# A change to a kernel

A Trainium2 kernel in raw Bass. Each change is traced through the code before it is run; then its result is given, and at the end why.

## The inputs

The reference program's inputs, by name, type and shape:

~~~text
L0_attn_a_x: float32 [2, 1024, 128]
L0_attn_a_time_maa_x: float32 [1, 1, 128]
L0_attn_a_time_maa_w: float32 [1, 1, 128]
L0_attn_a_time_maa_k: float32 [1, 1, 128]
L0_attn_a_time_maa_v: float32 [1, 1, 128]
L0_attn_a_time_maa_r: float32 [1, 1, 128]
L0_attn_a_maa_w1: float32 [128, 128]
L0_attn_a_maa_w2: float32 [4, 32, 128]
L0_attn_a_decay_w1: float32 [128, 64]
L0_attn_a_decay_w2: float32 [64, 128]
L0_attn_a_time_decay: float32 [1, 1, 128]
L0_attn_a_time_faaaa: float32 [1, 16, 1, 1, 8]
L0_attn_a_Wr: float32 [128, 128]
L0_attn_a_Wk: float32 [128, 128]
L0_attn_a_Wv: float32 [128, 128]
L0_attn_a_Wo: float32 [128, 128]
L0_attn_a_ln_g: float32 [128]
L0_attn_a_ln_b: float32 [128]
L0_attn_b_w_qkv: float32 [3072, 128]
L0_attn_b_w_out: float32 [128, 1024]
L0_attn_b_b_out: float32 [128]
L0_ffn_gate_w: float32 [128, 32]
L0_ffn_shared_gate_w: float32 [128, 256]
L0_ffn_shared_up_w: float32 [128, 256]
L0_ffn_shared_down_w: float32 [256, 128]
L0_ffn_routed_gate_w: float32 [32, 128, 256]
L0_ffn_routed_up_w: float32 [32, 128, 256]
L0_ffn_routed_down_w: float32 [32, 256, 128]
~~~

## The kernel

This version passes the check below. Parts that the changes do not touch are left out, as marked.

~~~python
from contextlib import ExitStack
import concourse.bass as bass
from concourse import mybir
F32 = mybir.dt.float32
BF16 = mybir.dt.bfloat16
I32 = mybir.dt.int32
U32 = mybir.dt.uint32
ALU = mybir.AluOpType
ACT = mybir.ActivationFunctionType
AX = mybir.AxisListType.X
P = 128
C = 128
BATCH = 2
SEQ = 1024
TOK = BATCH * SEQ
TILES = TOK // P
CHUNK = 512
CT = CHUNK // P
STEPS = TOK // CHUNK
HALVES = SEQ // CHUNK
EPS = 1e-5
ARENA = 23808
BACK_AT = ARENA - TOK
# ... lines 24 to 28 left out
D_B = 64
PAIRS = HEADS_B * D_B // P
LEVELS = 5
QK = 3 * CHUNK
TILES_B = QK // P
EXPERTS = 32
INNER = 256
WROW = 2 * INNER + INNER // P * C
SLOT_ROWS = 32
SLOTS = 96
SIDE = P // SLOT_ROWS
# ... lines 40 to 43 left out
CONST = {}
# ... lines 45 to 63 left out
def hybrid_block(nc, w, out):
    with ExitStack() as ctx:
# ... lines 66 to 69 left out
        psum = ctx.enter_context(nc.psum_tensor("psum", [P, 8 * 512], F32))
        bank = [psum[:, i * 512:i * 512 + 512] for i in range(8)]
        experts = sb("experts", [P, EXPERTS * WROW])
        x_tok = sb("x_tok", [P, TOK])
        const = sb("const", [P, CONST["pick"][0]])
# ... lines 75 to 88 left out
        used = [0]
        def carve(n):
            at = used[0]
            used[0] += n
            assert used[0] <= ARENA, used[0]
            return arena[:, at:at + n]
        def constant(name):
            at, width = CONST[name]
            return const[:, at:at + width]
        ident = constant("ident")
# ... lines 99 to 105 left out
        dve_chain, act_chain, pool_chain = sem("dve_chain"), sem("act_chain"), sem("pool_chain")
        ln_var, ln_rstd = sem("ln_var"), sem("ln_rstd")
# ... lines 108 to 112 left out
        def norm_first(dve, chain, src, centred, square):
# ... lines 114 to 117 left out
            dve.tensor_scalar(var, var, 1.0 / C, EPS, ALU.mult, ALU.add).then_inc(ln_var, 1)
        def norm_last(dve, centred, target, n):
            dve.wait_ge(ln_rstd, n + 1)
# ... lines 121 to 125 left out
        def norm_power(pool, n, var=var, rstd=rstd):
            pool.wait_ge(ln_var, n + 1)
            pool.tensor_tensor(rstd, var, constant("half")[:, 0:CT], ALU.pow).then_inc(ln_rstd, 1)
# ... lines 129 to 142 left out
        F_ROWS_AT, F_SMALL_AT = used[0], ARENA - 400
# ... lines 144 to 160 left out
        def after(eng, signal, count):
            if count > 0:
                eng.wait_ge(signal, count)
        def turned(columns):
            return columns.rearrange("p (h q j) -> p j q h", q=2, j=4)
        def a_pe(pe):
            def turn_x(c):
                pe.wait_ge(s["xn"], c + 1)
                pe.wait_ge(s["rows"], 1)
                after(pe, s["xs"], c)
                after(pe, s["yn_copied"], c - 3)
                for t in range(CT):
                    i = pe.transpose(XT_BANK[:, t * P:t * P + P], a_xn[:, t * C:t * C + C], ident)
                i.then_inc(s["xt"], 1)
# ... lines 175 to 232 left out
            def add_diagonal(c):
                pe.wait_ge(s["dv"], c + 1)
                pe.matmul(YB[:, :], ident, a_diag, start=False, stop=False).then_inc(s["dvacc"], 1)
# ... lines 236 to 278 left out
            def keep_busy(c, n):
                after(pe, s["y"], c)
                for _ in range(n):
                    pe.matmul(YB[:, :], ident, wrkvo, start=True, stop=True)
# ... lines 283 to 332 left out
        def a_act(act):
            chain = Chain(act, act_chain)
            def norm_x(c):
                act.wait_ge(s["shift"], c + 1)
                after(act, s["xt"], c)
                for t in range(CT):
                    i = act.activation(a_xn[:, t * C:t * C + C], x_tok[:, c * CHUNK + t * C:c * CHUNK + t * C + C],
                                       ACT.Identity, scale=a_rstd[0][c][:, t:t + 1], bias=a_shift[0][c][:, t:t + 1])
                i.then_inc(s["xn"], 1)
            def copy_x(c):
                x = a_x[c % 2]
                act.wait_ge(s["xt"], c + 1)
                after(act, s["proj"], 3 * (c - 1))
                after(act, s["xx"], c - 1)
                after(act, s["xs"], c)
                if c % HALVES:
                    act.activation(x[:, 0:1], a_x[0][:, CHUNK:CHUNK + 1], ACT.Copy)
                act.activation(x[:, 1:CHUNK + 1], XT_BANK[:, :], ACT.Copy).then_inc(s["xs"], 1)
# ... lines 351 to 371 left out
            def projected(c, n):
# ... lines 373 to 381 left out
                act.activation((a_v, a_k, a_r)[n][c % 2], WIDE[n][:, :], ACT.Copy).then_inc(s["rkv"], 1)
            def copy_diagonal(c):
                act.wait_ge(s["diag_in"], c + 1)
                after(act, s["dvacc"], c)
                act.activation(a_diag, OB[:, :], ACT.Copy).then_inc(s["diag"], 1)
            def copy_y(c):
# ... lines 388 to 390 left out
                act.activation(a_y, YB[:, :], ACT.Copy).then_inc(s["y"], 1)
# ... lines 392 to 406 left out
            act.activation(w1_before, w1, ACT.Copy, scale=maa_x).then_inc(s["mixers"], 1)
# ... lines 408 to 418 left out
            act.activation(a_decay[:, 0:1], OB[:, 0:1], ACT.Copy, scale=1.0 / N_A).then_inc(s["decay_mean"], 1)
            act.wait_ge(s["decay_mean"], 1)
            act.wait_ge(s["rows_in"], 1)
            act.activation(a_rows, XT_BANK[:, 0:2 * P], ACT.Copy).then_inc(s["rows"], 1)
# ... lines 423 to 471 left out
        def a_pool(pool):
            def power(which, c, seen):
                pool.wait_ge(s[("var", "var_y")[which]], seen)
                pool.tensor_tensor(a_rstd[which][c], a_stats[which][c][:, 1:2 * CT:2], constant("half")[:, 0:CT], ALU.pow)\
                    .then_inc(s[("rstd", "rstd_y")[which]], 1)
            def difference(c):
# ... lines 478 to 481 left out
                pool.tensor_tensor(a_xx, x[:, 0:CHUNK], x[:, 1:CHUNK + 1], ALU.subtract).then_inc(s["xx"], 1)
            def mixed(c, f):
                pool.wait_ge(s["shifted"], 2 * c + f - 1)
                pool.wait_ge(s["xx"], c + 1)
                pool.tensor_tensor(a_t[f], a_t[f], a_xx, ALU.mult).then_inc(s["tv"], 1)
            def products(c):
                pool.wait_ge(s["rkv"], 3 * c + 3)
                after(pool, s["diag_in"], c)
                pool.tensor_tensor(a_ruk, a_r[c % 2], a_k[c % 2], ALU.mult).then_inc(s["ruk"], 1)
            def weigh(c, m):
                pool.wait_ge(s["state"], N_A * c + m + 1)
                after(pool, s["picked"], 2 * c + (m >= HALF))
                pool.tensor_tensor(a_g[m % HALF], a_r[c % 2], a_state[:, m, 0:CHUNK], ALU.mult).then_inc(s["g"], 1)
            def diagonal(c):
                pool.wait_ge(s["diag"], c + 1)
                pool.tensor_tensor(a_diag, a_diag, a_v[c % 2], ALU.mult).then_inc(s["dv"], 1)
            pool.memset(a_spread, 0.0).then_inc(s["heads"], 1)
            pool.wait_ge(s["mixers"], 1)
            pool.tensor_tensor(w1_now, w1, w1_before, ALU.subtract).then_inc(s["mixers"], 1)
# ... lines 501 to 536 left out
        def a_dve(dve):
            chain = Chain(dve, dve_chain)
            def statistics(which, c):
                src = x_tok[:, c * CHUNK:c * CHUNK + CHUNK] if which == 0 else XT_BANK
                if which:
                    dve.wait_ge(s["yt"], c + 1)
                for t in range(CT):
                    i = dve.bn_stats(a_bn[:, 6 * t:6 * t + 6], src[:, t * C:t * C + C])
                chain(i)
                for t in range(CT):
                    i = dve.bn_aggr(a_stats[which][c][:, 2 * t:2 * t + 2], a_bn[:, 6 * t:6 * t + 6])
                chain(i)
                var = a_stats[which][c][:, 1:2 * CT:2]
                dve.tensor_scalar(var, var, EPS, None, ALU.add).then_inc(s[("var", "var_y")[which]], 1)
            def shift(which, c, seen):
                dve.wait_ge(s[("rstd", "rstd_y")[which]], seen)
                dve.scalar_tensor_tensor(a_shift[which][c], a_stats[which][c][:, 0:2 * CT:2], -1.0, a_rstd[which][c],
                                         ALU.mult, ALU.mult).then_inc(s[("shift", "shift_y")[which]], 1)
# ... lines 555 to 568 left out
            def key_value(c, m):
# ... lines 570 to 573 left out
                dve.tensor_tensor(a_kv[m % HALF], a_k[c % 2], WIDE[m % HALF][:, :], ALU.mult).then_inc(s["kv"], 1)
            def scan(c, m):
# ... lines 576 to 578 left out
                dve.tensor_tensor_scan(a_state[:, m, 1:CHUNK + 1], DECAYS[:, :], a_kv[m % HALF], a_state[:, m, 0:1],
                                       ALU.mult, ALU.add).then_inc(s["state"], 1)
            def add_output(c):
                dve.wait_ge(s["o"], c + 1)
                chunk = x_tok[:, c * CHUNK:c * CHUNK + CHUNK]
                dve.tensor_tensor(chunk, chunk, OB[:, :], ALU.add).then_inc(s["added"], 1)
# ... lines 585 to 606 left out
            dve.tensor_scalar(spare[:, :], spare[:, :], place_col[:, 0:1], None, ALU.add).then_inc(ids, 1)
# ... lines 608 to 656 left out
        used[0] = 0
# ... lines 658 to 663 left out
        used[0] = F_ROWS_AT
# ... lines 665 to 669 left out
        f_to = sb("to", [P, RUNS], U32)
# ... lines 671 to 678 left out
        used[0] = F_SMALL_AT
# ... lines 680 to 684 left out
        LN_F, LN_B = [0, 2 * STEPS], STEPS
        signals = ("ids shift xn xt xt_copied logits best scored scaled counts rank placed slot_col slot_row rows shared gated h y_shared down "
                   "gx_t gxt gu sg sh sh_t sht y y_copied to w_act w_dve").split()
        t = {n: sem("f_" + n) for n in signals}
        PER = {n: RUNS for n in signals}
        PER.update({n: STEPS for n in "shift xn xt xt_copied logits best scored scaled y_shared down".split()})
        PER.update({n: 1 for n in "ids counts rank placed slot_col slot_row rows".split()})
        PER.update(shared=4 * STEPS, gated=2 * STEPS, h=2 * STEPS)
# ... lines 693 to 698 left out
        def front_bank(c):
            return bank[2 + c % 2]
        def part_of(col, c, width=CT):
            return col[:, c * width:c * width + width]
        def front_statistics(dve, chain, c):
            for i in range(CT):
                ins = dve.bn_stats(f_bn[:, 6 * i:6 * i + 6], x_tok[:, c * CHUNK + i * C:c * CHUNK + i * C + C])
# ... lines 706 to 710 left out
            dve.tensor_scalar(var, var, EPS, None, ALU.add).then_inc(ln_var, 1)
        def front_power(pool, k, c):
            norm_power(pool, c + LN_F[k], f_stats[c][:, 1:2 * CT:2], f_rstd[c])
        def front_shift(dve, k, c):
            dve.wait_ge(ln_rstd, LN_F[k] + c + 1)
            dve.scalar_tensor_tensor(f_shift[c], f_stats[c][:, 0:2 * CT:2], -1.0, f_rstd[c], ALU.mult, ALU.mult)\
               .then_inc(t["shift"], 1)
        def front_norm(act, k, c):
            front_done(act, k, "shift", c + 1)
            for i in range(CT):
                ins = act.activation(f_xs[:, c * CT + i, 0:C], x_tok[:, c * CHUNK + i * C:c * CHUNK + i * C + C],
                                     ACT.Identity, scale=f_rstd[c][:, i:i + 1], bias=f_shift[c][:, i:i + 1])
            ins.then_inc(t["xn"], 1)
        def front_turn(pe, k, c):
            front_done(pe, k, "xn", c + 1)
            front_done(pe, k, "best", c - 1)
            for i in range(CT):
                mm = pe.transpose(front_bank(c)[:, i * P:i * P + P], f_xs[:, c * CT + i, 0:C], ident)
            mm.then_inc(t["xt"], 1)
        def front_copy(act, k, c):
            front_done(act, k, "xt", c + 1)
            act.activation(f_xt[:, c * CHUNK:c * CHUNK + CHUNK], front_bank(c)[:, :], ACT.Copy).then_inc(t["xt_copied"], 1)
        def front_logits(pe, k, c):
            front_done(pe, k, "xt_copied", c + 1)
            for i in range(CT):
                mm = pe.matmul(front_bank(c)[:, i * EXPERTS:i * EXPERTS + EXPERTS],
                               f_xt[:, c * CHUNK + i * P:c * CHUNK + i * P + P], gate_w[:, :], start=True, stop=True)
            mm.then_inc(t["logits"], 1)
        def route(dve, chain, k, c):
# ... lines 740 to 747 left out
            chain(dve.tensor_tensor(key, is_best, falling, ALU.mult))
# ... lines 749 to 756 left out
        def front_scale(pool, k, c):
# ... lines 758 to 760 left out
            pool.tensor_tensor(rows, rows, part_of(f_score, c).unsqueeze(2).to_broadcast([P, CT, C]), ALU.mult)\
                .then_inc(t["scaled"], 1)
        def row_ids(dve):
            dve.tensor_scalar(f_xs[:, :, C], constant("tile_start"), place_col[:, 0:1], None, ALU.add).then_inc(t["ids"], 1)
        def f_pe(pe, k):
# ... lines 766 to 782 left out
            pe.matmul(bank[1][:, :], ones_bf, f_one_hot[:, :], start=True, stop=True).then_inc(t["counts"], 1)
            pe.matmul(bank[0][:, :], later_bf, f_one_hot[:, :], start=True, stop=True).then_inc(t["rank"], 1)
            def shared_in(c):
                done(pe, "h", 2 * c)
                for n in (0, 2, 1, 3):
                    pe.matmul(bank[2 + n][:, :], shared_up[:, n * P:n * P + P], f_xt[:, c * CHUNK:c * CHUNK + CHUNK],
                              start=True, stop=True).then_inc(t["shared"], 1)
            def shared_out(c):
                done(pe, "h", 2 * c + 2)
                done(pe, "down", c)
                for i in range(CT):
                    for half in range(2):
                        mm = pe.matmul(bank[6][:, i * C:i * C + C], f_h[half][:, i * P:i * P + P],
                                       shared_down[:, half * C:half * C + C], start=(half == 0), stop=(half == 1))
                mm.then_inc(t["y_shared"], 1)
            for c in range(STEPS):
                shared_in(c)
                if c == 0:
                    done(pe, "slot_col", 1)
                    pe.matmul(bank[7][0:1, 0:P], f_slot_col, ident, start=True, stop=True).then_inc(t["slot_row"], 1)
# ... lines 803 to 810 left out
            def side_weights(s, at, n):
                return (experts[:, bass.ds(expert_at[s] + at, n)], f_w_act[s % 5][:, at:at + n],
                        f_w_dve[s % 5][:, at:at + n], f_w[s % 6][:, at:at + n])
            def turn_in(s):
                pe.wait_ge(slot_in[s % 8], 16 * (RUNS // 8 * k + s // 8 + 1))
                pe.transpose(bank[s % 2][:, 0:P], f_gx[s % 8][:, 0:C], ident).then_inc(t["gx_t"], 1)
            def gate_up(s):
# ... lines 818 to 821 left out
                for j, weights in enumerate(side_weights(s, 0, 2 * INNER)):
                    rows = slice(SLOT_ROWS * j, SLOT_ROWS * j + SLOT_ROWS)
                    mm = pe.matmul(bank[2 + s % 2][rows, :], f_gxt[s % 2][:, rows], weights, start=True, stop=True)
                mm.then_inc(t["gu"], 1)
            def turn_h(s):
                done(pe, "sh", s + 1)
                for half in range(2):
                    part = slice(half * P, half * P + P)
                    mm = pe.transpose(bank[4 + s % 2][:, part], f_sh[s % 2][:, part], ident)
                mm.then_inc(t["sh_t"], 1)
            def down(s):
                done(pe, "sht", s + 1)
                done(pe, "y_copied", s - 1)
                for half in range(2):
                    for j, weights in enumerate(side_weights(s, 2 * INNER + half * C, C)):
                        rows = slice(half * P + SLOT_ROWS * j, half * P + SLOT_ROWS * j + SLOT_ROWS)
                        mm = pe.matmul(bank[6 + s % 2][SLOT_ROWS * j:SLOT_ROWS * j + SLOT_ROWS, 0:C], f_sht[s % 2][:, rows],
                                       weights, start=(half == 0), stop=(half == 1))
                mm.then_inc(t["y"], 1)
# ... lines 841 to 851 left out
        def f_act(act, k):
# ... lines 853 to 874 left out
            for c in range(STEPS):
                for n in range(2):
                    done(act, "shared", 4 * c + 2 * n + 1)
                    done(act, "h", 2 * (c - 1) + n + 1)
                    act.activation(f_gated[n], bank[2 + n][:, :], ACT.Silu).then_inc(t["gated"], 1)
            def copy_in(s):
                done(act, "gx_t", s + 1)
                done(act, "gu", s - 1)
                act.activation(f_gxt[s % 2], bank[s % 2][:, 0:P], ACT.Copy).then_inc(t["gxt"], 1)
            def gate(s):
                done(act, "gu", s + 1)
                done(act, "sh", s - 1)
                act.activation(f_sg[s % 2], bank[2 + s % 2][:, 0:INNER], ACT.Silu).then_inc(t["sg"], 1)
            def copy_y(s):
                done(act, "y", s + 1)
                after(act, returned[s % 4], 16 * (RUNS // 4 * k + s // 4))
                act.activation(f_gy[s % 4], bank[6 + s % 2][:, 0:C], ACT.Copy).then_inc(t["y_copied"], 1)
            def copy_weights(s):
                done(act, "y", s - 4)
                at = act.value_load(f_slot_at[0:1, SIDE * s + 1:SIDE * s + 2], min_val=0, max_val=(EXPERTS - 1) * WROW)
                act.activation(f_w_act[s % 5], experts[:, bass.ds(at, WROW)], ACT.Copy).then_inc(t["w_act"], 1)
# ... lines 896 to 908 left out
        def f_dve(dve, chain, k):
# ... lines 910 to 934 left out
            chain(dve.tensor_tensor_scan(f_upto, constant("tile_reset"), bank[1][:, :], 0.0, ALU.mult, ALU.add))
            chain(dve.tensor_scalar(f_tiles, by(f_upto)[:, :, TILES - 1], SLOT_ROWS / 2 - 0.5, 1.0 / SLOT_ROWS,
                                    ALU.add, ALU.mult))
            chain(dve.tensor_scalar(f_tiles, f_tiles, ROUNDER, None, ALU.add))
            chain(dve.tensor_scalar(f_tiles, f_tiles, ROUNDER, None, ALU.subtract))
            chain(dve.tensor_tensor_scan(f_upto_slot, f_ones, f_tiles, 0.0, ALU.mult, ALU.add))
            chain(dve.tensor_tensor(f_first, f_upto_slot, f_tiles, ALU.subtract))
            chain(dve.tensor_scalar(f_first, f_first, float(SLOT_ROWS), None, ALU.mult))
            done(dve, "rank", 1)
            chain(dve.tensor_tensor(f_place, f_upto, bank[0][:, :], ALU.add))
            chain(dve.tensor_tensor(by(f_place), by(f_place), spread(f_first), ALU.add))
            chain(dve.tensor_tensor(f_place, f_place, f_one_hot[:, :], ALU.mult))
            chain(dve.reduce_sum(f_place_row, f_place.rearrange("p (e i) -> p i e", e=EXPERTS), AX))
            dve.tensor_copy(f_row[:, :], f_place_row).then_inc(t["placed"], 1)
            def product_shared(c):
                done(dve, "y_shared", c)
                for n in range(2):
                    done(dve, "shared", 4 * c + 2 * n + 2)
                    done(dve, "gated", 2 * c + n + 1)
                    dve.tensor_tensor(f_h[n], f_gated[n], bank[4 + n][:, :], ALU.mult).then_inc(t["h"], 1)
            def add_shared(c):
                chunk = x_tok[:, c * CHUNK:c * CHUNK + CHUNK]
                done(dve, "y_shared", c + 1)
                dve.tensor_tensor(chunk, chunk, bank[6][:, :], ALU.add).then_inc(t["down"], 1)
# ... lines 959 to 963 left out
            chain(dve.tensor_scalar(f_slot_row[0:1, :], bank[7][0:1, 0:SLOTS], float(WROW), None, ALU.mult))
# ... lines 965 to 969 left out
            def product(s):
                done(dve, "sg", s + 1)
                done(dve, "sh_t", s - 1)
                dve.tensor_tensor(f_sh[s % 2], f_sg[s % 2], bank[2 + s % 2][:, INNER:2 * INNER], ALU.mult)\
                   .then_inc(t["sh"], 1)
            def copy_h(s):
                done(dve, "sh_t", s + 1)
                done(dve, "y", s - 1)
                dve.tensor_copy(f_sht[s % 2], bank[4 + s % 2][:, 0:INNER]).then_inc(t["sht"], 1)
            def copy_weights(s):
                done(dve, "y", s - 4)
                at = dve.value_load(f_slot_at[0:1, SIDE * s + 2:SIDE * s + 3], min_val=0, max_val=(EXPERTS - 1) * WROW)
                dve.tensor_copy(f_w_dve[s % 5], experts[:, bass.ds(at, WROW)]).then_inc(t["w_dve"], 1)
# ... lines 983 to 994 left out
        def add_experts(dve, k, c):
            dve.wait_ge(gathered[c], 16 * (k + 1))
            part = slice(c * CHUNK, c * CHUNK + CHUNK)
            return dve.tensor_tensor(x_tok[:, part], x_tok[:, part], f_back[:, part], ALU.add)
        def f_pool(pool, k):
# ... lines 1000 to 1020 left out
            def address(s):
                pool.wait_ge(slot_in[s % 8], 16 * (RUNS // 8 * k + s // 8 + 1))
                pool.tensor_copy(f_to[:, s:s + 1], f_gx[s % 8][:, C:ROW]).then_inc(t["to"], 1)
            for s in range(2):
                address(s)
            for s in range(RUNS):
                if s + 2 < RUNS:
                    address(s + 2)
                done(pool, "to", s + 1)
# ... lines 1030 to 1032 left out
        def f_sp(sp, k):
# ... lines 1034 to 1036 left out
            def weights(s):
                done(sp, "y", s - 5)
                at = sp.value_load(f_slot_at[0:1, SIDE * s + 3:SIDE * s + 4], min_val=0, max_val=(EXPERTS - 1) * WROW)
                sp.dma_start(f_w[s % 6], w["experts"][:, bass.ds(at, WROW)]).then_inc(w_slot[s % 6], 16)
            def fetch(s):
                done(sp, "gx_t", s - 7)
                done(sp, "to", s - 7)
                sp.dma_start(f_gx[s % 8], sorted_x[k][s * P:s * P + P, :]).then_inc(slot_in[s % 8], 16)
            done(sp, "rows", 1)
            for s in range(6):
                if s % 2 == 0:
                    done(sp, "down", s // 2)
                weights(s)
            sp.wait_ge(scattered, 16 * TILES * (k + 1))
# ... lines 1051 to 1056 left out
            for j in range(4):
                sp.wait_ge(returned[j], 16 * (RUNS // 4) * (k + 1))
            for c in range(STEPS):
                sp.dma_start(tiles_of(f_back[:, c * CHUNK:c * CHUNK + CHUNK]),
                             y_tok[c * CHUNK:c * CHUNK + CHUNK].rearrange("(i p) c -> p i c", p=P)).then_inc(gathered[c], 16)
        used[0] = 0
        b_x = carve(TOK)
        b_odd, b_even = carve(TOK // 2), carve(TOK // 2)
        b_q, b_k = carve(QK), carve(QK)
        b_v = [carve(TILES_B * P).rearrange("p (i d) -> p i d", d=P) for _ in range(2)]
        b_s = carve(QK)
        b_max = carve(2 * TILES_B)
        b_e = [carve(QK) for _ in range(2)]
        b_y, b_zt, b_rec, b_yn = carve(SEQ), carve(SEQ), carve(SEQ), carve(SEQ)
        b_rz = carve(SEQ // 32)
        b_w, b_wo = [carve(3 * P) for _ in range(2)], [carve(C) for _ in range(2)]
        b_bias = carve(C)
        b_ones = carve(D_B)
# ... lines 1075 to 1087 stand in the diff
        w_in, wo_in, bias_in = [sem(f"b_w_in{r}") for r in range(2)], [sem(f"b_wo_in{r}") for r in range(2)], sem("b_bias_in")
        UNITS = BATCH * PAIRS
        IN = 8
        filled = []
# ... lines 1092 to 1103 stand in the diff
            a = a[:, 0:2 * CHUNK] if part == FINE else a[:, 2 * CHUNK:QK]
            return a.rearrange("p (h i k) -> p h i k", h=2, k=D_B)
        def qk_block(a, i, r):
            return a[:, i * P + r * 64:i * P + r * 64 + 64]
        def half_columns(a, c):
            b, r = c // HALVES, c % HALVES
            return a[:, b * SEQ:b * SEQ + SEQ].rearrange("p (i r k) -> p i r k", r=2, k=64)[:, :, r, :]
# ... lines 1111 to 1117 stand in the diff
                dst = dst[:, 0:2].rearrange("p i r (g k) -> p i r g k", k=16)
                return [(dst[:, :, r], pairs[:, r, :, :, side]) for r in range(2)]
            if level < 4:
                pairs = half.rearrange("p r (g two k) -> p r g two k", two=2, k=16)
                to = dst[:, level, :, 0:64] if level == 2 else dst[:, 3, :, 0:32]
                return [(to.rearrange("p r (g k) -> p r g k", k=16), pairs[:, :, :, side])]
            if level == 4:
                return [(dst[:, 3, :, 32:48], half[:, :, 16 * side:16 * side + 16])]
            return [(dst[:, 3, 1, 48:64], half[:, side, :])]
        def pooled_up_to(level, b):
            return (LEVELS + 1) * b + level + 1
        def places(r, i):
# ... lines 1130 to 1134 left out
                         [:, first:first + 4, 16:32, span - 1])]
            found = [(slice(0, 32), lambda a: a.rearrange("p (g c s) -> p g c s", c=32, s=8)[:, :, 16:32, 7]),
                     (slice(32, 48), lambda a: a[:, 256 + 15:512:16])]
            if r == 1:
                found.append((slice(48, 64), lambda a: a[:, 31:512:32]))
            return found
        def last_place(r, i, cols):
            return i == TILES_B - 1 and cols.stop == (48, 64)[r]
# ... lines 1143 to 1158 stand in the diff
                b, j = n // PAIRS, 2 * which + part
                x = b_x[:, b * SEQ + part * CHUNK:b * SEQ + part * CHUNK + CHUNK]
                if j == 0:
                    pe.wait_ge(w_in[n % 2], 16 * (n // 2) + 16)
                bank_free("in", n, j)
                pe.matmul(ring("in", n, j)[:, :], b_w[n % 2][:, which * P:which * P + P], x, start=True, stop=True)\
                  .then_inc(h["proj"], 1)
            def project_last(n):
                at = n // PAIRS * CHUNK + 3 * P
                bank_free("in", n, 4)
                for which, x in enumerate((b_odd, b_even)):
                    mm = pe.matmul(ring("in", n, 4)[:, which * P:which * P + P], b_w[n % 2][:, which * P:which * P + P],
                                   x[:, at:at + P], start=True, stop=True)
                mm.then_inc(h["proj"], 1)
            def values(n):
                b = n // PAIRS
                for i in range(TILES_B):
                    if i % 4 == 0:
                        bank_free("in", n, 5 + i // 4)
                    x = b_x[:, b * SEQ + i * P:b * SEQ + i * P + P] if i < 8 else \
                        b_even[:, b * CHUNK + (i - 8) * P:b * CHUNK + (i - 8) * P + P]
                    mm = pe.matmul(ring("in", n, 5 + i // 4)[:, i % 4 * P:i % 4 * P + P], x, b_w[n % 2][:, 2 * P:3 * P],
                                   start=True, stop=True)
                    if i % 4 == 3:
                        mm.then_inc(h["proj"], 1)
            def scores(n, part):
# ... lines 1185 to 1194 left out
                for i in range(part.start, part.stop):
                    for r in range(2):
                        for head in range(2):
                            rows = slice(head * D_B, head * D_B + D_B)
                            at = (i - part.start) * 64
                            mm = pe.matmul(S[head][64 * r:64 * r + 64, at:at + 64], qk_block(b_q, i, r)[rows],
                                           qk_block(b_k, i, r)[rows], start=False, stop=(i == part.stop - 1))
                mm.then_inc(h["scored"], 1)
            def weighted(n, part):
# ... lines 1204 to 1209 left out
                for i in range(part.start, part.stop):
                    for head in range(2):
                        for r in range(2):
                            rows, out = slice(64 * r, 64 * r + 64), slice(64 * head, 64 * head + 64)
                            for cols, place in places(r, i):
                                pe.matmul(place(Y[r][out]), b_v[n % 2][rows, i, out], e[rows, head, i - part.start, cols],
                                          start=(i == 0), stop=last_place(r, i, cols))
                if not rough:
                    after(pe, h["z_out"], n)
                    for head in range(2):
                        for r in range(2):
                            rows, out = slice(64 * r, 64 * r + 64), slice(64 * head, 64 * head + 64)
                            mm = pe.matmul(Z[r][out], b_ones[rows], b_e[n % 2][rows, head * CHUNK:head * CHUNK + CHUNK],
                                           start=True, stop=False)
                else:
                    for i in range(part.start, part.stop):
                        for head in range(2):
                            for r in range(2):
                                rows, out = slice(64 * r, 64 * r + 64), slice(64 * head, 64 * head + 64)
                                for cols, place in places(r, i):
                                    mm = pe.matmul(place(Z[r][out]), b_ones[rows], e[rows, head, i - part.start, cols],
                                                   start=False, stop=last_place(r, i, cols))
                mm.then_inc(h["summed"], 1)
            def project_out(n):
                pe.wait_ge(h["normed"], n + 1)
                pe.wait_ge(wo_in[n % 2], 16 * (n // 2) + 16)
                for i in range(SEQ // P):
                    if i % 4 == 0:
                        bank_free("out", n, i // 4)
                    mm = pe.matmul(ring("out", n, i // 4)[:, i % 4 * C:i % 4 * C + C], b_yn[:, i * P:i * P + P],
# ... lines 1240 to 1253 stand in the diff
            pe.wait_ge(h["packed_odd"], 1)
            project_last(0)
            values(0)
            for n in range(UNITS + 1):
                new, now, old = n + 1 < UNITS, n < UNITS, n >= 1
                if n + 1 == PAIRS:
                    pe.wait_ge(h["x"], STEPS)
                    pe.wait_ge(h["packed"], 2)
                    pe.wait_ge(h["packed_odd"], 2)
                if n == 0:
                    pe.wait_ge(h["ready"], 1)
                if new:
                    project(n + 1, 0, 0)
                    project(n + 1, 0, 1)
                    project(n + 1, 1, 0)
                    project(n + 1, 1, 1)
                if now:
                    scores(n, ROUGH)
                if new:
# ... lines 1273 to 1278 stand in the diff
                    project_out(n - 1)
                if now:
                    weighted(n, ROUGH)
                if new:
# ... lines 1283 to 1296 stand in the diff
                    act.wait_ge(h["pooled"], pooled_up_to(level, b))
                    for to, part in packed(level, 1, b_odd, b):
                        i = act.activation(to, part, ACT.Copy, scale=0.25 ** level)
                i.then_inc(h["packed_odd"], 1)
            def drain(n, j):
                act.wait_ge(h["proj"], IN * n + j + 1)
                src = ring("in", n, j)
                if j < 4:
# ... lines 1305 to 1307 left out
                    act.activation((b_q, b_k)[which][:, part * CHUNK:part * CHUNK + CHUNK], src, ACT.Copy,
                                   scale=(D_B ** -0.5, 1.0)[which]).then_inc(h["drained"], 1)
                elif j == 4:
                    after(act, h["scored"], 2 * n)
                    act.activation(b_q[:, QK - P:QK], src[:, 0:P], ACT.Copy, scale=D_B ** -0.5)
                    act.activation(b_k[:, QK - P:QK], src[:, P:2 * P], ACT.Copy).then_inc(h["drained"], 1)
                else:
                    after(act, h["summed"], 2 * (n - 1) - 1 if j < 7 else 2 * (n - 1))
                    act.activation(b_v[n % 2][:, 4 * (j - 5):4 * (j - 5) + 4, :], src.rearrange("p (i d) -> p i d", d=P),
                                   ACT.Copy).then_inc(h["drained"], 1)
# ... lines 1318 to 1321 left out
                    act.activation(e, e, ACT.Exp).then_inc(h["expd"], 1)
                else:
                    e = chunk_of(b_e[n % 2], part)
                    for tiles, scale in ((slice(0, 2), 0.25), (slice(2, 3), 0.0625), (slice(3, 4), 1.0)):
                        i = act.activation(e[:, :, tiles, :], e[:, :, tiles, :], ACT.Exp, scale=scale)
                    i.then_inc(h["expd"], 1)
            def copy_y(n):
# ... lines 1329 to 1348 stand in the diff
                    copy_y(n - 1)
                if new:
                    for j in range(4):
                        drain(n + 1, j)
                if now:
                    exponents(n, FINE)
                if new:
                    for j in range(4, 7):
                        drain(n + 1, j)
                if now:
# ... lines 1359 to 1364 stand in the diff
                for t in range(CT):
                    i = dve.bn_stats(b_bn[:, 6 * t:6 * t + 6], x_tok[:, c * CHUNK + t * C:c * CHUNK + t * C + C])
                chain(i)
                for t in range(CT):
                    i = dve.bn_aggr(b_stats[c][:, 2 * t:2 * t + 2], b_bn[:, 6 * t:6 * t + 6])
# ... lines 1370 to 1375 stand in the diff
                   .then_inc(h["shift"], 1)
# ... lines 1377 to 1390 stand in the diff
                x3 = x_tok[:, :].rearrange("p (i c) -> p i c", c=C)
                chain(dve.tensor_tensor(x3, x3, b_bias.unsqueeze(1).to_broadcast([P, TILES, C]), ALU.add))
            def soften(n, part):
                rough = part == ROUGH
                count = part.stop - part.start
                s4 = chunk_of(b_s, part)
                top = (b_max[:, 0:16] if part == FINE else b_max[:, 16:24]).rearrange("p (h i) -> p h i", h=2)
# ... lines 1398 to 1400 left out
                dve.tensor_tensor(s4, src, top.unsqueeze(3).to_broadcast([P, 2, count, 64]), ALU.subtract)\
# ... lines 1402 to 1406 left out
            def divide(n):
                dve.wait_ge(h["summed"], 2 * n + 2)
                dve.transpose(b_zt, psum[:, 6 * 512:8 * 512]).then_inc(h["z_out"], 1)
                dve.wait_ge(h["z_out"], n + 1)
                chain(dve.tensor_scalar(b_rz, b_zt[:, 0:SEQ:32], 1e-8, None, ALU.add))
                chain(dve.reciprocal(b_rz, b_rz))
                after(dve, h["normed"], n)
                dve.transpose(b_rec, b_rz.unsqueeze(2).to_broadcast([P, SEQ // 32, 32])).then_inc(h["divided"], 1)
                dve.wait_ge(h["divided"], n + 1)
            def gather_out(n):
                for j in range(2):
                    dve.wait_ge(h["o"], 2 * n + j + 1)
                    at = n // PAIRS * SEQ + j * CHUNK
                    part = slice(at, at + CHUNK)
                    dve.tensor_tensor(x_tok[:, part], x_tok[:, part], ring("out", n, j)[:, :], ALU.add)\
                       .then_inc(h["acc"], 1)
            def coarsen(n):
                for which, a in enumerate((b_q, b_k)):
# ... lines 1425 to 1430 left out
                    for r in range(2):
                        block = fine[:, :, r, 32 * side:32 * side + 32]
                        two = block.rearrange("p (i g) (k two) -> p i g k two", i=2, two=2)
                        dve.tensor_tensor(rough[:, 0:2, r].rearrange("p i (g k) -> p i g k", k=16),
                                          two[:, :, :, :, 0], two[:, :, :, :, 1], ALU.add)
                        four = fine[:, side::2, r].rearrange("p g (k four) -> p g k four", four=4)
                        i = dve.reduce_sum(rough[:, 2, r].rearrange("p (g k) -> p g k", k=16), four, AX)
# ... lines 1438 to 1487 stand in the diff
                pool.tensor_tensor(b_yn, b_y, b_rec, ALU.mult).then_inc(h["normed"], 1)
        def b_sp(sp):
            def weights_in(n):
                sp.dma_start(b_w[n % 2].rearrange("p (n c) -> p n c", c=P), w["w_qkv"][n % PAIRS])\
# ... lines 1492 to 1498 stand in the diff
                out_weights_in(n)
            for n in range(2, UNITS + 1):
                if n < UNITS:
                    sp.wait_ge(h["proj"], IN * (n - 2) + IN)
                    weights_in(n)
                if n >= 3:
                    sp.wait_ge(h["o"], 2 * (n - 3) + 2)
# ... lines 1506 to 1508 left out
        loads = [(const[:, :], w["constants"][:, 0:CONST["pick"][0]]), (vectors[:, :], w["vectors"]),
# ... lines 1510 to 1515 left out
        for m in range(N_A):
            rows = slice(32 * (m % 4) + 16 * (m // 4), 32 * (m % 4) + 16 * (m // 4) + HEADS_A)
            turned_loads.append((wo_turned[rows, :], w["wrkvo"][:, 3 * C:4 * C].rearrange("(h m) c -> m h c", m=N_A)[m]))
            turned_loads.append((ln_turned[rows, :], w["vectors"][:, 7:9].rearrange("(h m) c -> m h c", m=N_A)[m]))
# ... lines 1520 to 1522 left out
        def _(sp):
            sp.dma_start(tiles_of(x_tok[:, :]), w["x"].rearrange("i p c -> p i c")).then_inc(loaded_x, 16)
            for dst, src in loads:
                sp.dma_start(dst, src).then_inc(loaded, 16)
            for dst, src in turned_loads:
                sp.dma_start(dst, src).then_inc(loaded_turned, 16)
            for dst, src in later:
                sp.dma_start(dst, src).then_inc(loaded_later, 16)
            for i in range(EXPERT_LOADS):
                part = slice(i * EXPERTS * WROW // EXPERT_LOADS, (i + 1) * EXPERTS * WROW // EXPERT_LOADS)
                sp.dma_start(experts[:, part], w["experts"][:, part]).then_inc(loaded_experts, 16)
            sp.wait_ge(zero_row, 1)
            sp.wait_ge(ids, 2)
            for k in range(2):
                empty = sorted_x[k].rearrange("(s p) c -> p s c", p=P)
                sp.dma_start(empty[:, :, 0:C], zeros[:, :].unsqueeze(1).to_broadcast([P, RUNS, C])).then_inc(zeroed, 16)
                sp.wait_ge(zeroed, 32 * k + 16)
                sp.dma_start(empty[:, :, C], spare[:, :], allow_slow_non_contiguous=True).then_inc(zeroed, 16)
            f_sp(sp, 0)
            b_sp(sp)
            f_sp(sp, 1)
            for c in range(STEPS):
                sp.wait_ge(final, c + 1)
                sp.dma_start(out[c * CT:c * CT + CT].rearrange("i p c -> p i c"),
                             tiles_of(x_tok[:, c * CHUNK:c * CHUNK + CHUNK])).then_inc(stored, 16)
            sp.wait_ge(stored, 16 * STEPS)
        @block.tensor
        def _(pe):
# ... lines 1551 to 1555 left out
        def _(act):
            act.wait_ge(loaded, LOADS * 16)
            act.wait_ge(masks, 1)
            for n, name in enumerate(("mask_causal", "mask_block")):
                for j in range(4):
                    rows, at = slice(32 * j, 32 * j + 32), 64 * n + j % 2 * 32
                    act.activation(mask_bf[rows, at:at + 32], constant(name)[rows, :], ACT.Copy)
            for j in range(2):
                part = slice(64 * j, 64 * j + 64)
                i = act.activation(pair_bf[part, :].rearrange("p (a b) -> p a b", a=2),
                                   ident[part, part].unsqueeze(1).to_broadcast([64, 2, 64]), ACT.Copy)
# ... lines 1567 to 1572 left out
        def _(pool):
# ... lines 1574 to 1583 left out
        def _(dve):
# ... lines 1585 to 1590 left out
def _constants():
    import numpy as np
    c = np.zeros((P, CONST_COLS), np.float32)
    def put(name, value):
        at, width = CONST[name]
        c[:, at:at + width] = np.broadcast_to(value, (P, width))
    row = np.arange(P)
    put("ident", np.eye(P))
# ... lines 1599 to 1611 left out
    put("half", -0.5)
    return c
def kernel(**inputs):
# ... lines 1615 to 1644 left out
    for name, v in laid.items():
        v = np.ascontiguousarray(v)
        arrays["in_" + name] = v
        aps[name] = nc.dram_tensor("in_" + name, v.shape, mybir.dt.from_np(v.dtype), kind="ExternalInput").ap()
    out = nc.dram_tensor("out_0", (TILES, P, C), F32, kind="ExternalOutput").ap()
    hybrid_block(nc, aps, out)
    r = run(nc, [arrays], core_ids=[0])
    return r.results[0]["out_0"].reshape(BATCH, SEQ, C)
~~~

## The check

Each version is built for the chip and then run in the instruction-level simulator with its race detector on. The run must end, and the outputs must be finite and agree with the reference within bounds. A version can fail by a data race, a semaphore race, a deadlock, NaN or inf, wrong values, a read of memory that it has not written, or a refusal by the build. The simulator fills memory that was never written with NaN and refuses most reads of bytes that still belong to an earlier tile. The race detector takes semaphore waits and drains, with what follows from them, as order. Queue order serves between TensorE's matmuls and transposes, except in the row-tile case below; on another engine it does not order a compute instruction's write after an earlier compute instruction's read, whatever the distance. It also counts as data races, when nothing orders them, two engines on one PSUM bank and 32-partition quadrant, reads included; two matmuls from different row tiles of one tiling mode into one bank and quadrant; and two Pool instructions in which different Q7 cores both read or both write the same 16 partitions, the cores being counted from each operand's start partition. A wait on an engine's compute instruction covers its earlier compute instructions. Most reads of SBUF or PSUM bytes last written under another tensor's name are refused, padding included.

## Change 1, to the kernel above

~~~diff
--- before.py
+++ after.py
@@ -1075,13 +1075,17 @@
         b_bn, b_stats = carve(CT * 6), [carve(2 * CT) for _ in range(STEPS)]
         b_rstd, b_shift = ([carve(CT) for _ in range(STEPS)] for _ in range(2))
         assert used[0] <= BACK_AT, used[0]
-        b_norm = [b_y[:, 0:CHUNK], b_y[:, CHUNK:SEQ], b_zt[:, 0:CHUNK], b_zt[:, CHUNK:SEQ]]
-        b_pool, at = [b_x], 0
-        scratch = b_rec, b_yn
-        for level in range(1, LEVELS + 1):
-            width = TOK // 2 ** level
-            b_pool.append(scratch[0][:, 0:width] if level == 1 else scratch[1][:, at:at + width])
-            at += 0 if level == 1 else width
+        b_norm = [b_y[:, 0:CHUNK], b_y[:, CHUNK:SEQ]] + [carve(CHUNK) for _ in range(2)]
+        assert used[0] <= BACK_AT, used[0]
+        coarse_of = [[b_rec[:, 0:SEQ // 2], b_yn], [carve(SEQ // 2), carve(SEQ // 2)]]
+        assert used[0] <= F_SMALL_AT, used[0]
+        b_pool = [[], []]
+        for b in range(BATCH):
+            at = 0
+            for level in range(1, LEVELS + 1):
+                width = SEQ // 2 ** level
+                b_pool[b].append(coarse_of[b][0] if level == 1 else coarse_of[b][1][:, at:at + width])
+                at += 0 if level == 1 else width
         h = {n: sem("b_" + n) for n in (
             "shift xn xt x pooled packed packed_odd ready coarse proj drained scored subbed turned expd summed y_out z_out divided normed o "
             "acc").split()}
@@ -1092,12 +1096,16 @@
         for n in range(-1, UNITS + 1):
             if n + 1 < UNITS:
                 filled += [("in", n + 1, j) for j in range(IN)]
+            if n == 2:
+                filled += [("turn", c, 0) for c in (2, 3)]
             if n >= 1:
                 filled += [("out", n - 1, j) for j in range(2)]
         turn_of = {f: i for i, f in enumerate(filled)}
         def ring(kind, n, j):
             return bank[turn_of[kind, n, j] % 2]
         S, Y, Z = bank[2:4], bank[4:6], bank[6:8]
+        def turned_in(c):
+            return Z[c] if c < 2 else ring("turn", c, 0)
         scores_of = psum[:, 2 * 512:4 * 512].rearrange("p (h i k) -> p h i k", h=2, k=D_B)
         FINE, ROUGH = slice(0, 8), slice(8, TILES_B)
         def chunk_of(a, part):
@@ -1111,7 +1119,7 @@
         def rough_columns(a):
             return a.rearrange("p (b i r k) -> p b i r k", b=2, i=4, r=2)
         def packed(level, side, dst, b):
-            half = b_pool[level].rearrange("p (b r c) -> p b r c", b=2, r=2)[:, b]
+            half = b_pool[b][level - 1].rearrange("p (r c) -> p r c", r=2)
             dst = rough_columns(dst)[:, b]
             if level == 1:
                 pairs = half.rearrange("p r (i g two k) -> p r i g two k", i=2, two=2, k=16)
@@ -1143,16 +1151,22 @@
         def b_pe(pe):
             def turn_x(c):
                 pe.wait_ge(h["xn"], c + 1)
-                after(pe, h["x"], c)
+                if c >= 2:
+                    bank_free("turn", c, 0)
                 for i in range(CT):
-                    mm = pe.transpose(bank[7][:, i * P:i * P + P], b_norm[c][:, i * C:i * C + C], ident)
+                    mm = pe.transpose(turned_in(c)[:, i * P:i * P + P], b_norm[c][:, i * C:i * C + C], ident)
                 mm.then_inc(h["xt"], 1)
+            def keep_busy(times):
+                for _ in range(times):
+                    pe.matmul(Y[0], ident, const[:, 0:CHUNK], start=True, stop=True)
             def bank_free(kind, n, j):
                 before = turn_of[kind, n, j] - 2
                 if before >= 0:
                     kind, n, j = filled[before]
                     if kind == "in":
                         pe.wait_ge(h["drained"], IN * n + j + 1)
+                    elif kind == "turn":
+                        pe.wait_ge(h["x"], n + 1)
                     else:
                         pe.wait_ge(h["acc"], 2 * n + j + 1)
             def project(n, which, part):
@@ -1240,14 +1254,14 @@
                                    b_wo[n % 2], start=True, stop=True)
                     if i % 4 == 3:
                         mm.then_inc(h["o"], 1)
+            keep_busy(16)
             turn_x(0)
+            keep_busy(1)
             turn_x(1)
             pe.wait_ge(h["x"], 2)
             for which in range(2):
                 for part in range(2):
                     project(0, which, part)
-            turn_x(2)
-            turn_x(3)
             pe.wait_ge(masks, 2)
             scores(0, FINE)
             pe.wait_ge(h["packed"], 1)
@@ -1273,6 +1287,9 @@
                     project_last(n + 1)
                 if new:
                     values(n + 1)
+                if n == 2:
+                    turn_x(2)
+                    turn_x(3)
                 if now:
                     weighted(n, FINE)
                 if old:
@@ -1283,14 +1300,14 @@
                     scores(n + 1, FINE)
         def b_act(act):
             def norm_x(c):
-                act.wait_ge(h["shift"], c + 1)
+                act.wait_ge(h["shift"], c - 1)
                 for t in range(CT):
                     i = act.activation(b_norm[c][:, t * C:t * C + C], x_tok[:, c * CHUNK + t * C:c * CHUNK + t * C + C],
                                        ACT.Identity, scale=b_rstd[c][:, t:t + 1], bias=b_shift[c][:, t:t + 1])
                 i.then_inc(h["xn"], 1)
             def copy_x(c):
                 act.wait_ge(h["xt"], c + 1)
-                act.activation(half_columns(b_x, c), bank[7][:, :].rearrange("p (i k) -> p i k", k=64), ACT.Copy)\
+                act.activation(half_columns(b_x, c), turned_in(c).rearrange("p (i k) -> p i k", k=64), ACT.Copy)\
                    .then_inc(h["x"], 1)
             def pack(b):
                 for level in range(1, LEVELS + 1):
@@ -1329,20 +1346,13 @@
                 act.wait_ge(h["summed"], 2 * n + 2)
                 after(act, h["normed"], n)
                 act.activation(b_y, psum[:, 4 * 512:6 * 512], ACT.Copy).then_inc(h["y_out"], 1)
-            norm_x(0)
-            norm_x(1)
             copy_x(0)
-            norm_x(2)
             copy_x(1)
-            norm_x(3)
             for j in range(4):
                 drain(0, j)
             pack(0)
-            copy_x(2)
-            copy_x(3)
             for j in range(4, IN):
                 drain(0, j)
-            pack(1)
             for n in range(UNITS + 1):
                 new, now, old = n + 1 < UNITS, n < UNITS, n >= 1
                 if old:
@@ -1359,6 +1369,14 @@
                     exponents(n, ROUGH)
                 if new:
                     drain(n + 1, 7)
+                if n == 2:
+                    copy_x(2)
+                    copy_x(3)
+                if n == 1:
+                    norm_x(2)
+                    norm_x(3)
+                if n == 4:
+                    pack(1)
         def b_dve(dve, chain):
             def statistics(c):
                 chain(add_experts(dve, 0, c))
@@ -1370,6 +1388,12 @@
                 chain(i)
                 var = b_stats[c][:, 1:2 * CT:2]
                 dve.tensor_scalar(var, var, EPS, None, ALU.add).then_inc(ln_var, 1)
+            def norm_x(c):
+                dve.wait_ge(ln_rstd, LN_B + c + 1)
+                for t in range(CT):
+                    i = dve.tensor_scalar(b_norm[c][:, t * C:t * C + C], x_tok[:, c * CHUNK + t * C:c * CHUNK + t * C + C],
+                                          b_stats[c][:, 2 * t:2 * t + 1], b_rstd[c][:, t:t + 1], ALU.subtract, ALU.mult)
+                i.then_inc(h["xn"], 1)
             def shift(c):
                 dve.wait_ge(ln_rstd, LN_B + c + 1)
                 dve.scalar_tensor_tensor(b_shift[c], b_stats[c][:, 0:2 * CT:2], -1.0, b_rstd[c], ALU.mult, ALU.mult)\
@@ -1377,14 +1401,13 @@
             def pool_first(c):
                 dve.wait_ge(h["x"], c + 1)
                 two = half_columns(b_x, c).rearrange("p i (n two) -> p i n two", two=2)
-                to = b_pool[1][:, c * CHUNK // 2:(c + 1) * CHUNK // 2].rearrange("p (i n) -> p i n", i=8)
+                to = b_pool[c // HALVES][0].rearrange("p (r i n) -> p r i n", r=2, i=8)[:, c % HALVES]
                 dve.tensor_tensor(to, two[:, :, :, 0], two[:, :, :, 1], ALU.add).then_inc(h["pooled"], 1)
             def pool_rest(b):
                 for level in range(2, LEVELS + 1):
                     dve.wait_ge(h["pooled"], pooled_up_to(level - 1, b))
-                    two = b_pool[level - 1].rearrange("p (b n two) -> p b n two", b=2, two=2)[:, b]
-                    to = b_pool[level].rearrange("p (b n) -> p b n", b=2)[:, b]
-                    dve.tensor_tensor(to, two[:, :, 0], two[:, :, 1], ALU.add).then_inc(h["pooled"], 1)
+                    two = b_pool[b][level - 2].rearrange("p (n two) -> p n two", two=2)
+                    dve.tensor_tensor(b_pool[b][level - 1], two[:, :, 0], two[:, :, 1], ALU.add).then_inc(h["pooled"], 1)
             def add_bias():
                 dve.wait_ge(h["xn"], STEPS)
                 dve.wait_ge(bias_in, 16)
@@ -1438,50 +1461,61 @@
                 i.then_inc(h["coarse"], 1)
             statistics(0)
             statistics(1)
-            shift(0)
+            norm_x(0)
             for a in (b_odd, b_even):
                 chain(dve.memset(rough_columns(a)[:, :, 3, 0, 48:64], 0.0))
-            statistics(2)
-            shift(1)
-            statistics(3)
-            shift(2)
+            norm_x(1)
             pool_first(0)
-            shift(3)
             pool_first(1)
             pool_rest(0)
             coarsen(0)
-            pool_first(2)
-            pool_first(3)
-            pool_rest(1)
             for n in range(0, UNITS + 1):
                 if n < UNITS:
                     soften(n, FINE)
+                if n == 0:
+                    statistics(2)
+                    statistics(3)
                 if n == 1:
-                    dve.wait_ge(h["packed"], BATCH)
-                    dve.wait_ge(h["packed_odd"], BATCH)
+                    dve.wait_ge(h["packed"], 1)
+                    dve.wait_ge(h["packed_odd"], 1)
                 if n >= 1:
                     divide(n - 1)
                 if n < UNITS:
                     soften(n, ROUGH)
                 if n == 0:
-                    add_bias()
+                    shift(2)
+                    shift(3)
                 if n >= 1:
                     gather_out(n - 1)
                 if n + 1 < UNITS:
                     coarsen(n + 1)
+                if n == 3:
+                    pool_first(2)
+                    pool_first(3)
+                if n == 4:
+                    pool_rest(1)
+                if n == 5:
+                    add_bias()
             dve.wait_ge(h["acc"], 2 * UNITS)
         def b_pool_engine(pool):
-            for c in range(STEPS):
+            def power(c):
                 norm_power(pool, c + LN_B, b_stats[c][:, 1:2 * CT:2], b_rstd[c])
-            pool.memset(b_ones, 1.0).then_inc(h["ready"], 1)
-            for b in range(BATCH):
+            def pack(b):
                 for level in range(1, LEVELS + 1):
                     pool.wait_ge(h["pooled"], pooled_up_to(level, b))
                     for to, part in packed(level, 0, b_even, b):
                         i = pool.tensor_copy(to, part)
                 i.then_inc(h["packed"], 1)
-            pool.wait_ge(h["packed_odd"], BATCH)
+            power(0)
+            power(1)
+            pool.memset(b_ones, 1.0).then_inc(h["ready"], 1)
+            pack(0)
+            power(2)
+            power(3)
+            pool.wait_ge(h["packed_odd"], 1)
             for n in range(UNITS):
+                if n == 5:
+                    pack(1)
                 pool.wait_ge(h["y_out"], n + 1)
                 pool.wait_ge(h["divided"], n + 1)
                 after(pool, h["o"], 2 * n)
@@ -1492,7 +1526,6 @@
                   .then_inc(w_in[n % 2], 16)
             def out_weights_in(n):
                 sp.dma_start(b_wo[n % 2], w["w_out"][n % PAIRS]).then_inc(wo_in[n % 2], 16)
-            sp.wait_ge(h["xn"], 1)
             sp.dma_start(b_bias, w["b_out"].to_broadcast([P, C])).then_inc(bias_in, 16)
             for n in range(2):
                 weights_in(n)
~~~

### Trace

1. Hunks in order.
- Carves: `b_norm[2..3]` leave `b_zt` for new space; batch 1 gets its own `coarse_of[1]`; `b_pool` is split per batch.
- `filled` gains ("turn", 2) and ("turn", 3) at n == 2; `turned_in` uses banks 6 and 7 for c < 2 and a ring bank after that.
- `packed` re-indexes `b_pool`.
- `b_pe`: `turn_x` waits `bank_free`; `keep_busy` writes bank 4; `turn_x(2)` and `turn_x(3)` move into n == 2.
- `b_act`: `norm_x` handles only c = 2, 3 and waits `shift` at c - 1; `copy_x(2..3)` and `pack(1)` move into the loop.
- `b_dve`: a new `norm_x` for c = 0, 1; statistics(2..3), shift(2..3), pool_first(2..3) and pool_rest(1) move into the loop, `add_bias` from n == 0 to n == 5.
- `b_pool_engine`: power and pack are split, `pack(1)` at n == 5.
- `b_sp`: `sp.wait_ge(h["xn"], 1)` is removed.

2. Space. From 0, with QK = 1536 and TILES_B = 12: x 2048, odd and even 2048, q and k 3072, v 3072, s 1536, max 24, e 3072 give 14872. Four of SEQ give 18968, rz 19000, weights 20024, bias and ones 20216, bn and stats 20272, rstd and shift 20304. Two chunks of 512 give 21328, under BACK_AT = 21760. `coarse_of[1]` gives 22352, under F_SMALL_AT = 23408. Both asserts hold.

3. `coarse_of[1]` spans columns 21328 to 22352, and `f_back` starts at 21760. Does writing it destroy expert output? `pool_first(2)` runs at DVE n == 3. `statistics(3)`, at n == 0, reads `f_back` inside `chain(add_experts(...))`, which DVE passes first. Levels 2 to 5 need 256+128+64+32 = 480 of 512 columns.

4. SP's removed wait. Could the bias and weight DMAs overwrite live bytes of the earlier phase? `f_sp` ends with `sp.wait_ge(returned[j], ...)` for every slot, and those returns follow the `y` results, hence PE's weight reads. The remaining reader, `add_experts`, reads `f_back` from 21760 up; the DMAs land between 19000 and 20152. No live reader was found in the printed lines.

5. `xn` and `shift`. DVE `norm_x(0)` and `norm_x(1)` bring `xn` to 1 and 2. ACT `norm_x(2)` waits `shift` >= 1, from `shift(2)`, later on DVE than both; c = 3 waits 2. Then `xn` reaches 3 and 4, so the increments are ordered. DVE `norm_x` reads `b_rstd` after `ln_rstd` LN_B + c + 1; the operands are SBUF [P,1] pointers of one dtype.

6. `keep_busy` on bank 4. The last reader there is the earlier `copy_h`, and PE's `down(s)` waits `done(pe, "sht", s + 1)`, so all those reads are over. `turn_x(0)` on bank 6 waits `xn` 1, whose DVE producer follows `gathered`, which follows `returned` and so the ACT copies out of banks 6 and 7. Later writes to Z follow the exponentials, which ACT issues after `copy_x(0)` and `copy_x(1)`. No conflict there.

7. Ring at n == 2. PE issues in(3, 0..7), turn 2, turn 3, out(1, 0..1), the same order as `filled`. turn 2 waits on in(3,6) drained, turn 3 on in(3,7) drained, and out(1,0) waits `h["x"]` >= 3. ACT does `drain(3, 4..7)` before `copy_x(2)`. `exponents(2, ROUGH)` precedes that and needs DVE `soften(2, ROUGH)`, fed by `scores(2, ROUGH)`, which PE issued before the turns. No cycle.

8. Packing batch 1. `pooled_up_to(1, 1)` = 8: batch 0 gives 2 + 4 = 6 and `pool_first(2)` and `pool_first(3)` give 8. ACT `pack(1)` at the end of n == 4 waits on DVE `pool_rest(1)`, also at the end of n == 4, after `gather_out(3)` and `coarsen(5)`; unit 5's drains precede it on ACT. Pool's `pack(1)` comes before unit 5's wait for `y_out` 6. PE demands `packed` 2 at n = PAIRS - 1. HEADS_B is left out, so PAIRS is left open here; with PAIRS of 6 or more Pool arrives after unit 4, which PE has already fed. No deadlock is shown.

9. Batch 0's scratch: `b_rec` and `b_yn` are rewritten by `divide(0)` and by Pool. DVE waits `packed` 1 and `packed_odd` 1 at n == 1, and Pool waits `packed_odd` 1. `copy_y(0)` writes `b_y` over `b_norm[0..1]` after `summed`, which PE issues after the transposes. These close.

10. `add_bias` at n == 5. It was before any `gather_out`; now DVE runs `gather_out(4)`, `coarsen(6)`, `add_bias()`. `gather_out(4)` executes `dve.tensor_tensor(x_tok[:, part], x_tok[:, part], ring("out", n, j)[:, :], ALU.add)`, with `acc` reaching 9 and 10. `add_bias` reads and writes all of `x_tok`, whatever the batch of unit 4. Does a wait stand between them? Its own waits are `h["xn"]` >= 4, met from ACT's n == 1, and `bias_in`. Neither says anything about `acc` 10. Its `chain` orders only what follows it.

11. Could `coarsen(6)` supply the order? Its printed lines contain no chain; lines 1425 to 1430 are left out. Any wait there on unit 6's drains comes from in(6, ...), which PE projects before out(4, ...) in iteration 5, so `acc` 9 or 10 is not behind it. Unit 5's rough scores also precede `project_out(4)`. The first printed wait that reaches `acc` 9 and 10 is PE's `bank_free` for in(7, ...), one iteration later.

12. Does DVE queue order suffice? The detector does not let it order a write after an earlier read, and `gather_out(4)` reads the chunks that `add_bias` writes. There is also a read after a write: the Trainium skill's page on VectorE states that the pipeline DRAIN does not make a same-engine read-after-write safe. Earlier gathers are covered: for `acc` 7 and 8, PE's `bank_free` for in(6,0) and in(6,1) waited before `o` 9 was raised, and DVE waits for that. So only `gather_out(4)` is exposed.

13. Weighing. Space, the ring, the `xn` counts, packing and the shared scratch hold on the printed lines. The exposed pair is `gather_out(4)` against `add_bias` on `x_tok`, unordered on every schedule unless the unseen lines of `coarsen` happen to chain. In-order timing would probably still give right values, so the detector should speak first. The forecast is a data race in SBUF.

Verdict before the run: it fails with a data race (chance of passing: 21 in 100).

### Result

The version failed with a data race.

~~~text
RaceCondition: Single-core race (core 0)
READ(x_tok) without proper synchronization with prior op WRITE(x_tok) which is DVE instruction #512, but this READ is only synchronized with DVE instructions through #511.
Prior Instruction I-10906 : DVE TensorTensor wait:S[b_o]>=9 out=[dt.float32@x_tok_set:[[2048, 128], [1, 512]]] in=[dt.float32@x_tok_set:[[2048, 128], [1, 512]], dt.float32@psum_set:[[4096, 128], [1, 512]]] op=AluOpType.add  update:S[b_acc]++1
Current Instruction I-10922 : DVE TensorTensor wait:S[b_bias_in]>=16 out=[dt.float32@x_tok_set:[[2048, 128], [1, 2048]]] in=[dt.float32@x_tok_set:[[2048, 128], [1, 2048]], dt.float32@arena_set+20024:[[23808, 128], [0, 16], [1, 128]]] op=AluOpType.add  update:S[dve_chain]++1
~~~

## Trying a fix

Steps 10 to 12 found it: I-10906, waiting `b_o` >= 9, is the first half of `gather_out(4)`, and I-10922, waiting `b_bias_in` >= 16, is the moved `add_bias`, covered only through #511. Both halves must be finished, which `acc` >= 10 supplies just before `add_bias`.

~~~diff
--- before.py
+++ after.py
@@ -1496,4 +1496,5 @@
                     pool_rest(1)
                 if n == 5:
+                    dve.wait_ge(h["acc"], 2 * n)
                     add_bias()
             dve.wait_ge(h["acc"], 2 * UNITS)
~~~

Each `gather_out` raises `acc` twice, so units 0 to 4 bring it to 10, all issued on DVE before the new wait; it covers both halves and cannot deadlock. The `chain` in `add_bias` orders `gather_out(5)` behind it. No space or other count changes. The remaining risk is a fault later in the run, likely around batch 1's packing or the second feed-forward phase, which the first stop hid. Chance of passing: 86 in 100.

The patched version passed the check.

The run confirms that the wait for `acc` 10 cures the fault: both halves of `gather_out(4)` complete before `add_bias` starts. The feared later fault did not show. Only the overlap of `add_bias` with an unfinished gather is given up; every hunk of the change stays, though none was tested alone. The class `Chain` stands in left-out lines, so that `gather_out(5)` waits behind `add_bias` rests on the passing run. The patched version was not run on a chip.

## Why change 1 failed

The rule comes from the check: semaphore waits and drains, with what follows from them, count as order, and DVE queue order alone does not order a read after an earlier write. In the first kernel the order of the calls protected these lines: `add_bias()` ran at n == 0, before any `gather_out`, and its `chain` ordered what came later.

On a chip harm is unlikely (not run). The Trainium skill's VectorE page measures stale same-engine reads between consecutive ops, and reports that one intervening DVE op removes them; `coarsen(6)` puts several here. The same page still says AWS's compiler treats such a pair as needing a semaphore.

The trace in hindsight. The forecast was right. Step 10 decided it, and step 12 correctly narrowed the exposure to the last unit gathered.

The column counts of step 2 recount, and `arena_set+20024` in the message confirms the place of `b_bias`.

Step 11 rested on left-out lines of `coarsen`; the message settles that they supply no order. Step 8 left PAIRS open because HEADS_B is not printed; the message shows unit 4 writing `x_tok` at its start, so unit 4 belongs to batch 0 and PAIRS is at least 5. Step 6 could not see the start of `weighted`; the patched version passes with that part unchanged, so the check finds no fault there. Step 4 is wrong in one detail: `f_sp` does not end with the waits for `returned`, since the DMAs into `f_back` follow them. Its conclusion does not hang on this.

To carry over. To carry over, when an in-place update of a whole buffer moves to a later trip of a loop, list the same engine's reads and writes of that buffer which it now follows, and find a semaphore wait or an explicit drain that covers the latest of them.
